# A change to a kernel

A Trainium2 kernel in raw Bass. Each change is traced through the code before it is run; then its result is given, and at the end why.

## The inputs

From the reference program:

~~~python
kernel_name = 'mk_cond_resid_d1_seqx_r2_3a38c0'
_drawn_inputs = setup_inputs
def setup_inputs(seed: int=0):
    np.random.seed(seed)
    _w = jnp.asarray
    def _rec_inputs():
        import jax
        import jax.numpy as jnp
        _rk = jax.random.key(seed)
        x = -0.0003929 + 0.9999 * jax.random.normal(jax.random.fold_in(_rk, 1), (8, 1024, 512), jnp.float32)
        _lenS = 1024 - jax.random.randint(jax.random.fold_in(_rk, 7), (8,), 0, max(1, 1024 // 4) + 1, jnp.int32)
        _lenS2 = 1024 - jax.random.randint(jax.random.fold_in(_rk, 8), (8,), 0, max(1, 1024 // 4) + 1, jnp.int32)
        itok_BxS_2_50255 = jax.random.randint(jax.random.fold_in(_rk, 11), (8, 1024), 2, 25128, jnp.int32)
        cond_1024 = -0.00920427 + 1.00102 * jax.random.normal(jax.random.fold_in(_rk, 12), (8, 512), jnp.float32)
        return (x, itok_BxS_2_50255, cond_1024)
    x, itok_BxS_2_50255, cond_1024 = _rec_inputs()
    def _L0_cond_setup():
        import jax, jax.numpy as jnp
        import numpy as np
        HASH_PRIME = 5099
        MIN_CAPACITY = 4
        key = jax.random.key(seed)
        ks = jax.random.split(key, 8)
        B, T, D, F, E = (8, 1024, 512, 1024, 16)
        return {'x': jax.random.normal(ks[0], (B, T, D), dtype=jnp.float32), 'token_ids': jax.random.randint(ks[1], (B, T), 0, 50257, dtype=jnp.int32), 'shift_state': jax.random.normal(ks[2], (B, D), dtype=jnp.float32), 'time_maa_k': jax.random.uniform(ks[3], (D,), dtype=jnp.float32), 'time_maa_r': jax.random.uniform(ks[4], (D,), dtype=jnp.float32), 'w_recept': jax.random.normal(ks[5], (D, D), dtype=jnp.float32) * 0.02, 'w_key': jax.random.normal(ks[6], (E, D, F), dtype=jnp.float32) * 0.02, 'w_value': jax.random.normal(ks[7], (E, F, D), dtype=jnp.float32) * 0.02}
    _L0_cond_all = _L0_cond_setup()
    _L0_cond_in = {k: v for k, v in _L0_cond_all.items() if k in ('time_maa_k', 'time_maa_r', 'w_recept', 'w_key', 'w_value')}
    del _L0_cond_all
    return {'x': x, 'itok_BxS_2_50255': itok_BxS_2_50255, 'cond_1024': cond_1024, 'L0_cond_time_maa_k': _L0_cond_in['time_maa_k'], 'L0_cond_time_maa_r': _L0_cond_in['time_maa_r'], 'L0_cond_w_recept': _L0_cond_in['w_recept'], 'L0_cond_w_key': _L0_cond_in['w_key'], 'L0_cond_w_value': _L0_cond_in['w_value']}
def setup_inputs(seed=0):
    import zlib
    import numpy as np
    out = dict(_drawn_inputs(seed))
    spreads = {}
    factors = {'cond_1024': 8.0, 'L0_cond_time_maa_r': 8.0, 'L0_cond_w_recept': 6.101}
    for name, (base, spread) in spreads.items():
        noise = np.random.default_rng([zlib.crc32(name.encode()), seed]).standard_normal(out[name].shape)
        drawn = base * np.exp(spread * noise) if base else spread * noise
        out[name] = jnp.asarray(drawn.astype(out[name].dtype))
    for name, factor in factors.items():
        out[name] = (out[name] * factor).astype(out[name].dtype)
    return out
~~~

## The kernel

This version passes the check below. Parts that the changes do not touch are left out, as marked.

~~~python
import math
from contextlib import ExitStack
import concourse.bass as bass
from concourse import mybir
F32 = mybir.dt.float32
F32R = mybir.dt.float32r
BF16 = mybir.dt.bfloat16
I32 = mybir.dt.int32
ALU = mybir.AluOpType
ACT = mybir.ActivationFunctionType
AX_X = mybir.AxisListType.X
HASH_PRIME = 5099
P = 128
RAW_SLOTS = 3
H_SLOTS = 3
X_SLOTS = 3
BLOCK = 32
MIX_SLOTS = 5
WARM = 8
R_BANKS = 7
HALF = 256
JB = 2
def moe_token_shift(nc, x, pairs, xs_t, ids, maa_k, maa_r, w_recept_t, w_key, w_value, out, gates):
    B, T = ids.shape
    E, D, F = w_key.shape
    N = B * T
    C = N // E
    J = N // P
    ST = C // P
    A = N // P
    G = N // C
    Q = P // BLOCK
    DQ = D // Q
    SB = C // BLOCK
    GB = T // C
    JG = J // JB
    KD, KF = D // P, F // P
    assert E & (E - 1) == 0 and E * C == N and T & (T - 1) == 0 and T % J == 0 and T % C == 0
    assert D == 512 and F == 2 * D and ST == KD == Q == 4 and KF == 8 and G == 16
    assert DQ == KD * BLOCK
    unhash = pow(HASH_PRIME, -1, E)
    CHUNK = F
    FPC = CHUNK // D
    NCH = KD + KF // FPC
    N_CONST = 8
    PE_COUNT, PE_DROP, PE_INVERT, PE_SPREAD = 12, 22, 41, 44
    DVE_ROUTE = (6, 8, 14, 16, 18, 19, 24, 25, 26, 28, 29, 30, 32, 33, 34, 36, 37, 42, 45)
    FIRST_XK = (60, 61, 62, 63)
    FIRST_KEY = (46, 49, 52, 55)
    with ExitStack() as ctx:
        def sb(name, shape, dt):
            return ctx.enter_context(nc.sbuf_tensor(name, shape, dt))
        def psum(name):
            return ctx.enter_context(nc.psum_tensor(name, [P, 512], F32))
        def sem(name):
            return ctx.enter_context(nc.semaphore(name))
        ident = sb("ident", [P, P], F32)
        maar = sb("maar", [P, KD], F32)
        keep_r = sb("keep_r", [P, KD], F32)
        warm = sb("warm", [P, 512], BF16)
        maak = sb("maak", [P, KD], F32)
        sigmoid_table = sb("sigmoid_table", [P, 1], F32)
        mask = sb("mask", [P, A], F32)
        row_tok = sb("row_tok", [P, A], I32)
        row_pair = sb("row_pair", [P, E * SB], I32)
        raw = sb("raw", [P, RAW_SLOTS, CHUNK], F32)
        gate = sb("gate", [P, ST, D], F32)
        phase1_words = []
        with ExitStack() as phase1:
            def p1(name, shape, dt=F32):
                phase1_words.append(math.prod(shape[1:]))
                return phase1.enter_context(nc.sbuf_tensor(name, shape, dt))
            xT = p1("xT", [P, X_SLOTS, KD, 1 + C])
# ... lines 74 to 78 left out
            xr_lo = p1("xr_lo", [P, 2, KD, C], F32R)
        pair_odd = sb("pair_odd", [P, SB, 2 * DQ], F32)
        wv_hi = sb("wv_hi", [P, KF, D], F32R)
        wv_lo = sb("wv_lo", [P, KF, D], F32R)
        hid = sb("hid", [P, H_SLOTS, C], F32)
        h_hi = sb("h_hi", [P, KF, C], F32R)
        h_lo = sb("h_lo", [P, KF, C], F32R)
        sb("phase1_rest", [P, sum(phase1_words) - 4 * KF * C - H_SLOTS * C - SB * 2 * DQ], F32)
        with ExitStack() as routing:
            def rt(name, shape, dt=F32):
                return routing.enter_context(nc.sbuf_tensor(name, shape, dt))
            residue = rt("residue", [P, E], I32)
            residue_b = rt("residue_b", [P, E], BF16)
            segment = rt("segment", [P, E, J], BF16)
# ... lines 93 to 96 left out
            ones = rt("ones", [P, P], BF16)
            totals = rt("totals", [P, E], BF16)
            drop_total = rt("drop_total", [P, 1], BF16)
            index_b = rt("index_b", [P, P, JB], BF16)
            index_j = rt("index_j", [P, J], BF16)
            oh_b = rt("oh_b", [P, JG, P, JB], BF16)
            oh_a = rt("oh_a", [P, JG, A, JB], BF16)
            oh_aw = rt("oh_aw", [P, JG, 2, A, JB], BF16)
            b_b = rt("b_b", [P, J], BF16)
            a_b = rt("a_b", [P, J], BF16)
            wide = {name: rt(name, [P, J], dt) for name, dt in (
                ("id_i", I32), ("id_low", I32), ("id_low_b", BF16), ("e_i", I32), ("e_f", F32),
                ("slot_keep", F32), ("within", F32), ("keep", F32), ("drop", F32), ("drop_cum", F32),
                ("drop_rank", F32), ("slot_drop", F32), ("slot_diff", F32), ("slot_i", I32),
                ("b_i", I32), ("a_i", I32), ("ones_j", F32))}
            slot_base = rt("slot_base", [P, E])
            off = rt("off", [P, E])
            filled = rt("filled", [P, E])
            empty = rt("empty", [P, E])
            empty_incl = rt("empty_incl", [P, E])
            empty_excl = rt("empty_excl", [P, E])
            lane = rt("lane", [P, 1])
            slot_pos = rt("slot_pos", [P, ST])
            select = rt("select", [P, Q, Q, BLOCK])
            lane_i = rt("lane_i", [P, 1], I32)
            quarter_i = rt("quarter_i", [P, 1], I32)
            quarter = rt("quarter", [P, 1])
            tok_j = rt("tok_j", [P, A])
            tok_f = rt("tok_f", [P, A])
        id_i = wide["id_i"][:, :]
        wk_hi = sb("wk_hi", [P, KD, F], F32R)
        wk_lo = sb("wk_lo", [P, KD, F], F32R)
        xrow = sb("xrow", [P, ST, D], F32)
        pair_even = sb("pair_even", [P, SB, 2 * DQ], F32)
        prev_t = sb("prev_t", [P, 2, C], F32)
        cur_t = sb("cur_t", [P, 2, C], F32)
        xk_hi = sb("xk_hi", [P, KD, C], F32R)
        xk_lo = sb("xk_lo", [P, KD, C], F32R)
        pair = [pair_even, pair_odd]
        acc = [psum(f"acc{i}") for i in range(R_BANKS)]
        rt_bank = psum("rt_bank")
        def r_bank(n):
            return acc[(n + (R_BANKS - G * ST % R_BANKS)) % R_BANKS]
        count_ps = rt_bank[:, 0:2 * E]
        drop_ps = rt_bank[:, 2 * E:2 * E + 1]
        inv_ps = rt_bank[:, P:P + 2 * A]
        tok_ps = rt_bank[:, 2 * P:2 * P + Q * A]
        s_ids = sem("s_ids")
        s_maar = sem("s_maar")
        s_warm = sem("s_warm")
        s_keep = sem("s_keep")
        s_x_half = sem("s_x_half")
# ... lines 149 to 158 left out
        s_gat = [sem(f"s_gat{t}") for t in range(ST)]
        s_scat = [sem(f"s_scat{t}") for t in range(ST)]
        s_zero = sem("s_zero")
        s_ident = sem("s_ident")
        s_table = sem("s_table")
        s_const = sem("s_const")
        s_index = sem("s_index")
        s_route = sem("s_route")
        s_totals = sem("s_totals")
        s_drops = sem("s_drops")
        s_count = sem("s_count")
        s_oh = sem("s_oh")
        s_inv = sem("s_inv")
        s_tok = sem("s_tok")
        s_spread = sem("s_spread")
        s_rows = sem("s_rows")
        s_wrhi = sem("s_wrhi")
        s_wrlo = sem("s_wrlo")
# ... lines 177 to 200 left out
        def _(sp):
            def load_group(g, k):
                if g >= X_SLOTS:
                    sp.wait_ge(s_mix, KD * (g - X_SLOTS) + k + 1)
                first = g * C + g // GB
                sp.dma_start(xT[:, g % X_SLOTS, k, :],
                             xs_t[k * P:(k + 1) * P, first:first + 1 + C]).then_inc(
                                 s_x[g % X_SLOTS][k], 16)
            def store_gates(g):
                for t in range(ST):
                    sp.wait_ge(s_sig, g * ST + t + 1)
                    sp.dma_start(gates[g * C + t * P:g * C + (t + 1) * P, :],
                                 gate[:, t, :]).then_inc(s_store[t], 16)
            key = w_key.rearrange("e (k p) f -> e k p f", p=P)
            value = w_value.rearrange("e (c i p) d -> e c p i d", p=P, i=FPC)
            def load_weight(n):
                e, c = divmod(n, NCH)
                if n >= RAW_SLOTS:
                    sp.wait_ge(s_wlo, n - RAW_SLOTS + 1)
                slot = raw[:, n % RAW_SLOTS, :]
                if c < KD:
                    sp.dma_start(slot, key[e, c]).then_inc(s_raw[n % RAW_SLOTS], 16)
                else:
                    sp.dma_start(slot.rearrange("p (i d) -> p i d", i=FPC),
                                 value[e, c - KD]).then_inc(s_raw[n % RAW_SLOTS], 16)
            sp.dma_start(xT[:, 0, 0, 0:1 + HALF], xs_t[0:P, 0:1 + HALF]).then_inc(s_x_half, 16)
            sp.dma_start(xT[:, 0, 0, 1 + HALF:1 + C], xs_t[0:P, 1 + HALF:1 + C]).then_inc(s_x[0][0], 16)
            sp.dma_start(wr_raw[:, 0, HALF:D], w_recept_t[0:P, HALF:D]).then_inc(s_wrec[0], 16)
            for k in range(1, KD):
                load_group(0, k)
                sp.dma_start(wr_raw[:, k, :], w_recept_t[k * P:(k + 1) * P, :]).then_inc(s_wrec[k], 16)
            for k in range(KD):
                load_group(1, k)
            sp.dma_start(id_i, ids.rearrange("b (q j) -> (b q) j", j=J)).then_inc(s_ids, 16)
            sp.dma_start(maak[:, :], maa_k[:, :]).then_inc(s_maak, 16)
            for n in range(RAW_SLOTS):
                load_weight(n)
            for k in range(KD):
                load_group(2, k)
            for g in range(G):
                if g + X_SLOTS < G:
                    for k in range(KD):
                        load_group(g + X_SLOTS, k)
                for c in range(KD):
                    if FIRST_KEY[c] // KD == g:
                        load_weight(RAW_SLOTS + c)
                store_gates(g)
            for n in range(RAW_SLOTS + KD, E * NCH):
                load_weight(n)
        @block.gpsimd
        def _(pool):
            small_ints = {"allow_small_or_imprecise_dtypes": True}
            pool.memset(warm[:, :], 0.0).then_inc(s_warm, 1)
            pool.memset(ident[:, :], 0.0).then_inc(s_zero, 1)
            pool.wait_ge(s_zero, 1)
            pool.affine_select(out=ident[:, :], in_=ident[:, :], compare_op=ALU.not_equal, fill=1.0,
                               base=0, pattern=[[-1, P]], channel_multiplier=1).then_inc(s_ident, 1)
            pool.iota(residue[:, :], [[unhash, E]], base=0, channel_multiplier=0).then_inc(s_table, 1)
            pool.wait_ge(s_maar, 16)
            pool.tensor_scalar(keep_r[:, :], maar[:, :], -1.0, 1.0, ALU.mult, ALU.add).then_inc(s_keep, 1)
            pool.memset(segment[:, :, :], 1.0).then_inc(s_zero, 1)
            pool.wait_ge(s_zero, 2)
            pool.memset(segment[:, :, 0:1], 0.0).then_inc(s_table, 1)
            pool.memset(tri[:, :], 1.0).then_inc(s_zero, 1)
            pool.memset(ones[:, :], 1.0).then_inc(s_const, 1)
            pool.wait_ge(s_zero, 3)
            pool.affine_select(out=tri[:, :], in_=tri[:, :], compare_op=ALU.is_gt, fill=0.0,
                               base=0, pattern=[[1, P]], channel_multiplier=-1).then_inc(s_const, 1)
            pool.iota(slot_base[:, :], [[C, E]], base=-1, channel_multiplier=0,
                      **small_ints).then_inc(s_const, 1)
            pool.memset(wide["ones_j"][:, :], 1.0).then_inc(s_const, 1)
            pool.iota(lane[:, :], [[0, 1]], base=0, channel_multiplier=1,
                      **small_ints).then_inc(s_const, 1)
            pool.iota(lane_i[:, :], [[0, 1]], base=0, channel_multiplier=1).then_inc(s_const, 1)
            pool.iota(slot_pos[:, :], [[P, ST]], base=0, channel_multiplier=1,
                      **small_ints).then_inc(s_const, 1)
            pool.iota(index_j[:, :], [[1, J]], base=0, channel_multiplier=0,
                      **small_ints).then_inc(s_const, 1)
            pool.iota(index_b[:, :, :], [[1, P], [0, JB]], base=0, channel_multiplier=0,
                      **small_ints).then_inc(s_index, 1)
            def gather(table, e, t, rows, dst, s):
                a = e * ST + t
                pool.indirect_dma_start(dst, None, table,
                                        bass.IndirectOffsetOnAxis(rows[:, a:a + 1], 0)).then_inc(s, 16)
            def gather_cur(e, t):
                if e > 0:
                    pool.wait_ge(s_scat[t], 16 * e)
                gather(x, e, t, row_tok, xrow[:, t, :], s_cur[t])
            def gather_gate(e, t):
                if e > 0:
                    pool.wait_ge(s_res, (e - 1) * ST + t + 1)
                gather(gates, e, t, row_tok, gate[:, t, :], s_gat[t])
            def gather_pairs(e):
                if e >= 2:
                    pool.wait_ge(s_block, 2 * KD * (e - 1))
                for i in range(SB):
                    a = e * SB + i
                    pool.indirect_dma_start(pair[e % 2][:, i, :], None, pairs,
                                            bass.IndirectOffsetOnAxis(row_pair[:, a:a + 1], 0)).then_inc(
                                                s_pair[e % 2], 16)
            def scatter(e, t):
                a = e * ST + t
                pool.wait_ge(s_res, e * ST + t + 1)
                pool.indirect_dma_start(out, bass.IndirectOffsetOnAxis(row_tok[:, a:a + 1], 0),
                                        xrow[:, t, :], None).then_inc(s_scat[t], 16)
            pool.wait_ge(s_rows, 1)
            gather_pairs(0)
            for t in range(ST):
                gather_cur(0, t)
# ... lines 310 to 330 left out
        def weight_dst(n, key, value):
            c = n % NCH
            return key[:, c, :] if c < KD else value[:, (c - KD) * FPC:(c - KD + 1) * FPC, :].rearrange(
                "p i d -> p (i d)")
        @block.scalar
        def _(act):
            def base_xr(n):
                g, k = divmod(n, KD)
                act.wait_ge(s_x[g % X_SLOTS][k], 16 * (g // X_SLOTS + 1))
                if g == 0:
                    act.wait_ge(s_keep, 1)
                if n >= MIX_SLOTS:
                    act.wait_ge(s_rlo, n - MIX_SLOTS + 1)
                act.activation(mix[:, n % MIX_SLOTS, :], xT[:, g % X_SLOTS, k, 1:1 + C], ACT.Copy,
                               scale=keep_r[:, k:k + 1]).then_inc(s_base, 1)
            def split_xr(g, k):
                n = g * KD + k
                act.wait_ge(s_mix, n + 1)
                if g >= 2:
                    if k < KD - 1:
                        act.wait_ge(s_chunk, (KD - 1) * (g - 2) + k + 1)
                    else:
                        act.wait_ge(s_R, ST * (g - 1))
                act.copy(xr_hi[:, g % 2, k, :], mix[:, n % MIX_SLOTS, :]).then_inc(s_rhi, 1)
            def sigmoids(g):
                for t in range(ST):
                    act.wait_ge(s_R, g * ST + t + 1)
                    if g > 0:
                        act.wait_ge(s_store[t], 16 * g)
                    act.activation(gate[:, t, :], r_bank(g * ST + t)[:, :], ACT.Sigmoid).then_inc(s_sig, 1)
            def split_weight(n):
                e, c = divmod(n, NCH)
                act.wait_ge(s_raw[n % RAW_SLOTS], 16 * (n // RAW_SLOTS + 1))
                if n == 0:
                    act.wait_ge(s_rows, 1)
                if e > 0 and c == 0:
                    act.wait_ge(s_U, KF * e)
                if e > 0 and c == KD:
                    act.wait_ge(s_D, ST * e)
                act.copy(weight_dst(n, wk_hi, wv_hi), raw[:, n % RAW_SLOTS, :]).then_inc(s_whi, 1)
            def split_xk(e, k):
                act.wait_ge(s_xk, e * KD + k + 1)
                if e > 0:
                    act.wait_ge(s_U, KF * e)
                act.copy(xk_hi[:, k, :], prev_t[:, k % 2, :]).then_inc(s_xhi, 1)
            def relu(n):
                act.wait_ge(s_U, n + 1)
                if n >= H_SLOTS:
                    act.wait_ge(s_hlo, n - H_SLOTS + 1)
                act.activation(hid[:, n % H_SLOTS, :], acc[n % 4][:, :], ACT.Relu).then_inc(s_relu, 1)
            def split_hidden(n):
                act.wait_ge(s_sq, n + 1)
                act.copy(h_hi[:, n % KF, :], hid[:, n % H_SLOTS, :]).then_inc(s_hhi, 1)
            def split_w_recept(k):
                act.wait_ge(s_wrec[k], 16)
                act.copy(wr_hi[:, k, :], wr_raw[:, k, :]).then_inc(s_wrhi, 1)
            act.dma_start(maar[:, :], maa_r[:, :]).then_inc(s_maar, 16)
            act.dma_start(wr_raw[:, 0, 0:HALF], w_recept_t[0:P, 0:HALF]).then_inc(s_wr_half, 16)
            act.wait_ge(s_ident, 1)
            act.activation(sigmoid_table[:, :], ident[:, 0:1], ACT.Sigmoid)
            act.wait_ge(s_wr_half, 16)
            act.copy(wr_hi[:, 0, 0:HALF], wr_raw[:, 0, 0:HALF])
            act.wait_ge(s_wrec[0], 16)
# ... lines 394 to 429 left out
        def _(dve):
            steps = [0]
            v = {name: t[:, :] for name, t in wide.items()}
            def step(ins, read_next=True):
                steps[0] += 1
                ins.then_inc(s_route, 1)
                if read_next:
                    dve.wait_ge(s_route, steps[0])
            def over_j(w):
                return w[:, :].unsqueeze(2).to_broadcast([P, w.shape[1], J])
            def over(w, n):
                return w.unsqueeze(1).to_broadcast([P, n, w.shape[1]])
            def by_group(w, n):
                return w.rearrange("p (g i) -> p g i", i=JB).unsqueeze(2).to_broadcast(
                    [P, w.shape[1] // JB, n, JB])
            def each_group(w, n):
                return w.unsqueeze(1).to_broadcast([P, n, w.shape[1], JB])
            def by_slots(w):
                return w[:, :, :].rearrange("p e j -> p j e")
            def routing():
                dve.wait_ge(s_table, 1)
                step(dve.tensor_scalar(residue[:, :], residue[:, :], E - 1, None, ALU.bitwise_and))
                step(dve.tensor_copy(residue_b[:, :], residue[:, :]), False)
                dve.wait_ge(s_ids, 16)
                step(dve.tensor_scalar(v["id_low"], v["id_i"], E - 1, None, ALU.bitwise_and))
                step(dve.tensor_copy(v["id_low_b"], v["id_low"]))
                step(dve.tensor_tensor(onehot[:, :, :], over(v["id_low_b"], E), over_j(residue_b),
                                       ALU.is_equal))
                yield
                dve.wait_ge(s_table, 2)
                dve.wait_ge(s_const, N_CONST)
                step(dve.tensor_tensor_scan(cum[:, :, :].rearrange("p e j -> p (e j)"),
                                            segment[:, :, :].rearrange("p e j -> p (e j)"),
                                            onehot[:, :, :].rearrange("p e j -> p (e j)"), 0.0,
                                            ALU.mult, ALU.add))
                dve.tensor_copy(totals[:, :], cum[:, :, J - 1]).then_inc(s_totals, 1)
                step(dve.tensor_scalar(v["e_i"], v["id_low"], HASH_PRIME % E, None, ALU.mult))
                step(dve.tensor_scalar(v["e_i"], v["e_i"], E - 1, None, ALU.bitwise_and))
                step(dve.tensor_copy(v["e_f"], v["e_i"]), False)
                yield
                dve.wait_ge(s_count, 1)
                step(dve.tensor_tensor(off[:, :], count_ps[:, 0:E], slot_base[:, :], ALU.add), False)
# ... lines 472 to 476 left out
                step(dve.tensor_tensor_scan(empty_incl[:, :], v["ones_j"][:, 0:E], empty[:, :], 0.0,
                                            ALU.mult, ALU.add))
# ... lines 479 to 482 left out
                step(dve.scalar_tensor_tensor(v["within"], v["e_f"], -float(C), v["slot_keep"],
                                              ALU.mult, ALU.add))
                step(dve.tensor_scalar(v["drop"], v["within"], float(C), None, ALU.is_ge))
                step(dve.tensor_tensor_scan(v["drop_cum"], v["ones_j"], v["drop"], 0.0, ALU.mult,
                                            ALU.add))
                dve.tensor_copy(drop_total[:, :], v["drop_cum"][:, J - 1:J]).then_inc(s_drops, 1)
                step(dve.tensor_scalar(v["keep"], v["within"], float(C), None, ALU.is_lt), False)
                yield
                dve.wait_ge(s_count, 2)
                step(dve.tensor_scalar(v["drop_rank"], v["drop_cum"], drop_ps[:, 0:1], -1.0,
                                       ALU.add, ALU.add))
                step(dve.tensor_tensor(prod[:, :, :], over(v["drop_rank"], E), over_j(empty_excl),
                                       ALU.is_ge))
                yield
                step(dve.tensor_tensor(prod[:, :, :], prod[:, :, :], over_j(filled), ALU.mult))
                yield
                step(dve.tensor_reduce(v["slot_drop"], by_slots(prod), AX_X, ALU.add))
                yield
                step(dve.tensor_tensor(v["slot_drop"], v["slot_drop"], v["drop_rank"], ALU.add))
                step(dve.tensor_tensor(v["slot_diff"], v["slot_keep"], v["slot_drop"], ALU.subtract))
                step(dve.tensor_tensor(v["slot_diff"], v["slot_diff"], v["keep"], ALU.mult))
                step(dve.tensor_tensor(v["slot_i"], v["slot_diff"], v["slot_drop"], ALU.add))
                step(dve.tensor_scalar(v["a_i"], v["slot_i"], P.bit_length() - 1, None,
                                       ALU.logical_shift_right), False)
                step(dve.tensor_scalar(v["b_i"], v["slot_i"], P - 1, None, ALU.bitwise_and))
                step(dve.tensor_copy(a_b[:, :], v["a_i"]), False)
                step(dve.tensor_copy(b_b[:, :], v["b_i"]))
                yield
                dve.wait_ge(s_index, 1)
                for q in range(4):
                    js = slice(q * J // 4, (q + 1) * J // 4)
                    gs = slice(q * JG // 4, (q + 1) * JG // 4)
                    step(dve.tensor_tensor(oh_b[:, gs, :, :], by_group(b_b[:, js], P),
                                           each_group(index_b[:, :, :], JG // 4), ALU.is_equal), q == 3)
                    yield
                step(dve.tensor_tensor(oh_a[:, :, :, :], by_group(a_b[:, :], A),
                                       each_group(index_b[:, 0:A, :], JG), ALU.is_equal))
                yield
                step(dve.tensor_scalar(oh_aw[:, :, 0, :, :], oh_a[:, :, :, :], lane[:, 0:1], None,
                                       ALU.mult), False)
                yield
                dve.tensor_tensor(oh_aw[:, :, 1, :, :], oh_a[:, :, :, :], by_group(index_j[:, :], A),
                                  ALU.mult).then_inc(s_oh, 1)
                step(dve.tensor_tensor(mask[:, :].rearrange("p (e t) -> p e t", t=ST),
                                       slot_pos[:, :].unsqueeze(1).to_broadcast([P, E, ST]),
                                       filled[:, :].unsqueeze(2).to_broadcast([P, E, ST]), ALU.is_lt),
                     False)
                yield
                dve.wait_ge(s_ident, 1)
                step(dve.tensor_copy(select[:, :, :, :],
                                     ident[:, :].rearrange("p (b r) -> p b r", b=Q).unsqueeze(2)
                                     .to_broadcast([P, Q, Q, BLOCK])), False)
                dve.wait_ge(s_inv, 1)
                step(dve.tensor_copy(tok_j[:, :], inv_ps[:, A:2 * A]))
                dve.scalar_tensor_tensor(tok_f[:, :], inv_ps[:, 0:A], float(J), tok_j[:, :],
                                         ALU.mult, ALU.add).then_inc(s_tok, 1)
                dve.wait_ge(s_tok, 1)
                step(dve.tensor_copy(row_tok[:, :], tok_f[:, :]))
                step(dve.tensor_scalar(quarter_i[:, :], lane_i[:, :], BLOCK.bit_length() - 1, None,
                                       ALU.logical_shift_right))
                step(dve.tensor_copy(quarter[:, :], quarter_i[:, :]))
                yield
                dve.wait_ge(s_spread, 1)
                dve.tensor_scalar(row_pair[:, :].rearrange("p (a b) -> p b a", b=Q),
                                  tok_ps[:, :].rearrange("p (b a) -> p b a", b=Q), float(Q),
                                  quarter[:, 0:1], ALU.mult, ALU.add).then_inc(s_rows, 1)
                yield
            def mix_xr(g, k):
                n = g * KD + k
                slot = mix[:, n % MIX_SLOTS, :]
                dve.wait_ge(s_base, n)
                dve.scalar_tensor_tensor(slot, xT[:, g % X_SLOTS, k, 0:C], maar[:, k:k + 1], slot,
                                         ALU.mult, ALU.add).then_inc(s_mix, 1)
            def split_xr(n):
                g, k = divmod(n, KD)
                dve.wait_ge(s_rhi, n)
                dve.tensor_tensor(xr_lo[:, g % 2, k, :], mix[:, n % MIX_SLOTS, :],
                                  xr_hi[:, g % 2, k, :].bitcast(F32), ALU.subtract).then_inc(s_rlo, 1)
            def split_weight(n):
                dve.wait_ge(s_whi, n + 1)
                dve.tensor_tensor(weight_dst(n, wk_lo, wv_lo), raw[:, n % RAW_SLOTS, :],
                                  weight_dst(n, wk_hi, wv_hi).bitcast(F32), ALU.subtract).then_inc(s_wlo, 1)
            def mix_xk(e, c):
# ... lines 566 to 571 left out
                for half, dst in enumerate((prev, cur)):
                    first = half * DQ + c * BLOCK
                    dve.transpose(dst.rearrange("p (s r) -> p s r", r=BLOCK),
                                  pair[e % 2][:, :, first:first + BLOCK]).then_inc(s_block, 1)
                dve.wait_ge(s_block, 2 * n + 2)
                dve.tensor_tensor(prev, prev, cur, ALU.subtract).then_inc(s_xdiff, 1)
                dve.wait_ge(s_xdiff, n + 1)
                dve.scalar_tensor_tensor(prev, prev, maak[:, c:c + 1], cur,
                                         ALU.mult, ALU.add).then_inc(s_xk, 1)
            def split_xk(e, k):
                dve.wait_ge(s_xhi, e * KD + k + 1)
                dve.tensor_tensor(xk_lo[:, k, :], prev_t[:, k % 2, :], xk_hi[:, k, :].bitcast(F32),
                                  ALU.subtract).then_inc(s_xlo, 1)
            def square(n):
                dve.wait_ge(s_relu, n + 1)
                h = hid[:, n % H_SLOTS, :]
                dve.tensor_tensor(h, h, h, ALU.mult).then_inc(s_sq, 1)
            def split_hidden(n):
                dve.wait_ge(s_hhi, n + 1)
                dve.tensor_tensor(h_lo[:, n % KF, :], hid[:, n % H_SLOTS, :],
                                  h_hi[:, n % KF, :].bitcast(F32), ALU.subtract).then_inc(s_hlo, 1)
            def result(e, t):
                n = e * ST + t
                dve.wait_ge(s_D, n + 1)
                dve.wait_ge(s_gat[t], 16 * (e + 1))
                dve.wait_ge(s_cur[t], 16 * (e + 1))
                dve.scalar_tensor_tensor(gate[:, t, :], acc[t][:, :], mask[:, n:n + 1], gate[:, t, :],
                                         ALU.mult, ALU.mult).then_inc(s_y, 1)
                dve.wait_ge(s_y, n + 1)
                dve.tensor_tensor(xrow[:, t, :], gate[:, t, :], xrow[:, t, :], ALU.add).then_inc(s_res, 1)
            def first_xr():
                halves = (slice(0, HALF), slice(HALF, C))
# ... lines 604 to 608 left out
                for i, h in enumerate(halves):
                    dve.wait_ge(s_diff, i + 1)
                    dve.scalar_tensor_tensor(xr_hi[:, 0, 0, h], mix[:, 0, h], maar[:, 0:1], here[i],
                                             ALU.mult, ALU.add).then_inc(s_hi_half, 1)
                dve.wait_ge(s_wrhi, 1)
                dve.tensor_tensor(wr_lo[:, 0, :], wr_raw[:, 0, :], wr_hi[:, 0, :].bitcast(F32),
                                  ALU.subtract).then_inc(s_wrlo, 1)
                dve.wait_ge(s_hi_half, 2)
                dve.scalar_tensor_tensor(mix[:, 0, :], mix[:, 0, :], maar[:, 0:1], xT[:, 0, 0, 1:1 + C],
                                         ALU.mult, ALU.add).then_inc(s_mix, 1)
                dve.wait_ge(s_mix, 1)
                dve.tensor_tensor(xr_lo[:, 0, 0, :], mix[:, 0, :], xr_hi[:, 0, 0, :].bitcast(F32),
# ... lines 621 to 683 left out
        def _(pe):
            def triple(bank, hi, lo, m_hi, m_lo, first, last):
                pe.matmul(bank[:, :], hi, m_hi, start=first, stop=False)
                pe.matmul(bank[:, :], hi, m_lo, start=False, stop=False)
                return pe.matmul(bank[:, :], lo, m_hi, start=False, stop=last)
            def warm_up():
                pe.wait_ge(s_warm, 1)
                for i in range(WARM):
                    pe.matmul(acc[0][:, :], warm[:, 0:P], warm[:, :], start=True, stop=True)
            def first_receptance(k):
                pe.wait_ge(s_wrhi, k + 1)
                if k > 0:
                    pe.wait_ge(s_rhi, k)
                for t in range(ST):
                    if k == 0 and t % 2 == 0:
                        pe.wait_ge(s_hi_half, 1 + t // 2)
                    pe.matmul(r_bank(t)[:, :], xr_hi[:, 0, k, t * P:(t + 1) * P], wr_hi[:, k, :],
                              start=(k == 0), stop=False)
                pe.wait_ge(s_wrlo, k + 1)
                for t in range(ST):
                    pe.matmul(r_bank(t)[:, :], xr_hi[:, 0, k, t * P:(t + 1) * P], wr_lo[:, k, :],
                              start=False, stop=False)
                pe.wait_ge(s_rlo, k + 1)
                for t in range(ST):
                    mm = pe.matmul(r_bank(t)[:, :], xr_lo[:, 0, k, t * P:(t + 1) * P], wr_hi[:, k, :],
                                   start=False, stop=False)
                mm.then_inc(s_chunk, 1)
            def receptance(g, k):
                pe.wait_ge(s_rlo, g * KD + k + 1)
                if g == 0:
                    pe.wait_ge(s_wrlo, k + 1)
                for t in range(ST):
                    n = g * ST + t
                    if k == 0 and n >= R_BANKS:
                        pe.wait_ge(s_sig, n - R_BANKS + 1)
                    rows = slice(t * P, (t + 1) * P)
                    mm = triple(r_bank(n), xr_hi[:, g % 2, k, rows], xr_lo[:, g % 2, k, rows],
                                wr_hi[:, k, :], wr_lo[:, k, :], k == 0, k == KD - 1)
                    if k == KD - 1:
                        mm.then_inc(s_R, 1)
                    elif t == ST - 1:
                        mm.then_inc(s_chunk, 1)
            def count():
                pe.wait_ge(s_totals, 1)
                pe.matmul(count_ps[:, 0:E], tri[:, :], totals[:, :], start=True, stop=True)
                pe.matmul(count_ps[:, E:2 * E], ones[:, :], totals[:, :], start=True,
                          stop=True).then_inc(s_count, 1)
            def count_drops():
                pe.wait_ge(s_drops, 1)
                pe.matmul(drop_ps[:, 0:1], tri[:, :], drop_total[:, :], start=True,
                          stop=True).then_inc(s_count, 1)
            def invert():
                pe.wait_ge(s_oh, 1)
                for j in range(J):
                    jg, i = divmod(j, JB)
                    mm = pe.matmul(inv_ps[:, 0:2 * A], oh_b[:, jg, :, i],
                                   oh_aw[:, jg, :, :, i].rearrange("p h a -> p (h a)"),
                                   start=(j == 0), stop=(j == J - 1))
                mm.then_inc(s_inv, 1)
            def spread():
                pe.wait_ge(s_tok, 1)
                for b in range(Q):
                    mm = pe.matmul(tok_ps[:, b * A:(b + 1) * A],
                                   select[:, b, :, :].rearrange("p q r -> p (q r)"), tok_f[:, :],
                                   start=True, stop=True)
                mm.then_inc(s_spread, 1)
            def up(e, m):
                n = e * KF + m
                if m >= 4:
                    pe.wait_ge(s_relu, n - 3)
                elif e == 0:
                    pe.wait_ge(s_sig, G * ST - R_BANKS + m + 1)
                else:
                    pe.wait_ge(s_y, (e - 1) * ST + m + 1)
                cols = slice(m * P, (m + 1) * P)
                for k in range(KD):
                    if m == 0:
                        pe.wait_ge(s_wlo, e * NCH + k + 1)
                        pe.wait_ge(s_xlo, e * KD + k + 1)
                    mm = triple(acc[m % 4], wk_hi[:, k, cols], wk_lo[:, k, cols], xk_hi[:, k, :],
                                xk_lo[:, k, :], k == 0, k == KD - 1)
                mm.then_inc(s_U, 1)
            def down(e, t):
                pe.wait_ge(s_relu, e * KF + 5 + t)
                rows = slice(t * P, (t + 1) * P)
                for k in range(KF):
                    if t == 0:
                        if k % FPC == 0:
                            pe.wait_ge(s_wlo, e * NCH + KD + k // FPC + 1)
                        pe.wait_ge(s_hlo, e * KF + k + 1)
                    mm = triple(acc[t], h_hi[:, k, rows], h_lo[:, k, rows], wv_hi[:, k, :], wv_lo[:, k, :],
                                k == 0, k == KF - 1)
                mm.then_inc(s_D, 1)
            warm_up()
            for g in range(G):
                for k in range(KD):
                    if g == 0 and k < KD - 1:
                        first_receptance(k)
                    else:
                        receptance(g, k)
                    for part, at in ((count, PE_COUNT), (count_drops, PE_DROP),
                                     (invert, PE_INVERT), (spread, PE_SPREAD)):
                        if g * KD + k == at:
                            part()
            for e in range(E):
                for m in range(KF):
# ... lines 790 to 792 left out
def kernel(**inputs):
# ... lines 794 to 800 left out
    B, T, D = x.shape
    E, _, F = w_key.shape
    xs = _np.concatenate([cond[:, None, :], x], axis=1)
    q, c, r = P // BLOCK, D // P, BLOCK
    arrays = {
        "x": _np.ascontiguousarray(x).reshape(B * T, D),
# ... lines 807 to 820 left out
    args = [nc.dram_tensor(name, a.shape, _mybir.dt.from_np(a.dtype), kind="ExternalInput").ap()
            for name, a in arrays.items()]
    out = nc.dram_tensor("out", (B * T, D), _mybir.dt.float32, kind="ExternalOutput").ap()
    gates = nc.dram_tensor("gates", (B * T, D), _mybir.dt.float32, kind="Internal").ap()
# ... lines 825 to 828 left out
~~~

## The check

Each version is built for the chip and then run in the instruction-level simulator with its race detector on. The run must end, and the outputs must be finite and agree with the reference within bounds. A version can fail by a data race, a semaphore race, a deadlock, NaN or inf, wrong values, a read of memory that it has not written, or a refusal by the build. The simulator fills memory that was never written with NaN and refuses most reads of bytes that still belong to an earlier tile. The race detector takes semaphore waits and drains, with what follows from them, as order. Queue order serves between TensorE's matmuls and transposes, except in the row-tile case below; on another engine it does not order a compute instruction's write after an earlier compute instruction's read, whatever the distance. It also counts as data races, when nothing orders them, two engines on one PSUM bank and 32-partition quadrant, reads included; two matmuls from different row tiles of one tiling mode into one bank and quadrant; and two Pool instructions in which different Q7 cores both read or both write the same 16 partitions, the cores being counted from each operand's start partition. A wait on an engine's compute instruction covers its earlier compute instructions. Most reads of SBUF or PSUM bytes last written under another tensor's name are refused, padding included.

## Change 1, to the kernel above

~~~diff
--- before.py
+++ after.py
@@ -19,7 +19,6 @@
 WARM = 8
 R_BANKS = 7
 HALF = 256
-JB = 2
 def moe_token_shift(nc, x, pairs, xs_t, ids, maa_k, maa_r, w_recept_t, w_key, w_value, out, gates):
     B, T = ids.shape
     E, D, F = w_key.shape
@@ -33,7 +32,6 @@
     DQ = D // Q
     SB = C // BLOCK
     GB = T // C
-    JG = J // JB
     KD, KF = D // P, F // P
     assert E & (E - 1) == 0 and E * C == N and T & (T - 1) == 0 and T % J == 0 and T % C == 0
     assert D == 512 and F == 2 * D and ST == KD == Q == 4 and KF == 8 and G == 16
@@ -42,9 +40,9 @@
     CHUNK = F
     FPC = CHUNK // D
     NCH = KD + KF // FPC
-    N_CONST = 8
-    PE_COUNT, PE_DROP, PE_INVERT, PE_SPREAD = 12, 22, 41, 44
-    DVE_ROUTE = (6, 8, 14, 16, 18, 19, 24, 25, 26, 28, 29, 30, 32, 33, 34, 36, 37, 42, 45)
+    N_CONST = 6
+    PE_COUNT, PE_DROP = 12, 19
+    DVE_ROUTE = (6, 8, 14, 15, 16, 17, 21, 22, 23, 24, 56)
     FIRST_XK = (60, 61, 62, 63)
     FIRST_KEY = (46, 49, 52, 55)
     with ExitStack() as ctx:
@@ -54,7 +52,6 @@
             return ctx.enter_context(nc.psum_tensor(name, [P, 512], F32))
         def sem(name):
             return ctx.enter_context(nc.semaphore(name))
-        ident = sb("ident", [P, P], F32)
         maar = sb("maar", [P, KD], F32)
         keep_r = sb("keep_r", [P, KD], F32)
         warm = sb("warm", [P, 512], BF16)
@@ -97,32 +94,23 @@
             ones = rt("ones", [P, P], BF16)
             totals = rt("totals", [P, E], BF16)
             drop_total = rt("drop_total", [P, 1], BF16)
-            index_b = rt("index_b", [P, P, JB], BF16)
-            index_j = rt("index_j", [P, J], BF16)
-            oh_b = rt("oh_b", [P, JG, P, JB], BF16)
-            oh_a = rt("oh_a", [P, JG, A, JB], BF16)
-            oh_aw = rt("oh_aw", [P, JG, 2, A, JB], BF16)
-            b_b = rt("b_b", [P, J], BF16)
-            a_b = rt("a_b", [P, J], BF16)
+            tok_id = rt("tok_id", [P, J], I32)
+            tok_q = rt("tok_q", [P, Q * A], I32)
             wide = {name: rt(name, [P, J], dt) for name, dt in (
                 ("id_i", I32), ("id_low", I32), ("id_low_b", BF16), ("e_i", I32), ("e_f", F32),
                 ("slot_keep", F32), ("within", F32), ("keep", F32), ("drop", F32), ("drop_cum", F32),
                 ("drop_rank", F32), ("slot_drop", F32), ("slot_diff", F32), ("slot_i", I32),
-                ("b_i", I32), ("a_i", I32), ("ones_j", F32))}
+                ("b_i", I32), ("a_i", I32), ("place", I32), ("ones_j", F32))}
             slot_base = rt("slot_base", [P, E])
             off = rt("off", [P, E])
             filled = rt("filled", [P, E])
             empty = rt("empty", [P, E])
             empty_incl = rt("empty_incl", [P, E])
             empty_excl = rt("empty_excl", [P, E])
-            lane = rt("lane", [P, 1])
             slot_pos = rt("slot_pos", [P, ST])
-            select = rt("select", [P, Q, Q, BLOCK])
             lane_i = rt("lane_i", [P, 1], I32)
             quarter_i = rt("quarter_i", [P, 1], I32)
             quarter = rt("quarter", [P, 1])
-            tok_j = rt("tok_j", [P, A])
-            tok_f = rt("tok_f", [P, A])
         id_i = wide["id_i"][:, :]
         wk_hi = sb("wk_hi", [P, KD, F], F32R)
         wk_lo = sb("wk_lo", [P, KD, F], F32R)
@@ -139,8 +127,7 @@
             return acc[(n + (R_BANKS - G * ST % R_BANKS)) % R_BANKS]
         count_ps = rt_bank[:, 0:2 * E]
         drop_ps = rt_bank[:, 2 * E:2 * E + 1]
-        inv_ps = rt_bank[:, P:P + 2 * A]
-        tok_ps = rt_bank[:, 2 * P:2 * P + Q * A]
+        slot_tok = nc.dram_tensor("slot_tok", (N, 1), I32, kind="Internal").ap()
         s_ids = sem("s_ids")
         s_maar = sem("s_maar")
         s_warm = sem("s_warm")
@@ -159,18 +146,15 @@
         s_gat = [sem(f"s_gat{t}") for t in range(ST)]
         s_scat = [sem(f"s_scat{t}") for t in range(ST)]
         s_zero = sem("s_zero")
-        s_ident = sem("s_ident")
         s_table = sem("s_table")
         s_const = sem("s_const")
-        s_index = sem("s_index")
         s_route = sem("s_route")
         s_totals = sem("s_totals")
         s_drops = sem("s_drops")
         s_count = sem("s_count")
-        s_oh = sem("s_oh")
-        s_inv = sem("s_inv")
+        s_place = sem("s_place")
+        s_put = [sem(f"s_put{i}") for i in range(4)]
         s_tok = sem("s_tok")
-        s_spread = sem("s_spread")
         s_rows = sem("s_rows")
         s_wrhi = sem("s_wrhi")
         s_wrlo = sem("s_wrlo")
@@ -251,33 +235,24 @@
         def _(pool):
             small_ints = {"allow_small_or_imprecise_dtypes": True}
             pool.memset(warm[:, :], 0.0).then_inc(s_warm, 1)
-            pool.memset(ident[:, :], 0.0).then_inc(s_zero, 1)
-            pool.wait_ge(s_zero, 1)
-            pool.affine_select(out=ident[:, :], in_=ident[:, :], compare_op=ALU.not_equal, fill=1.0,
-                               base=0, pattern=[[-1, P]], channel_multiplier=1).then_inc(s_ident, 1)
             pool.iota(residue[:, :], [[unhash, E]], base=0, channel_multiplier=0).then_inc(s_table, 1)
             pool.wait_ge(s_maar, 16)
             pool.tensor_scalar(keep_r[:, :], maar[:, :], -1.0, 1.0, ALU.mult, ALU.add).then_inc(s_keep, 1)
             pool.memset(segment[:, :, :], 1.0).then_inc(s_zero, 1)
-            pool.wait_ge(s_zero, 2)
+            pool.wait_ge(s_zero, 1)
             pool.memset(segment[:, :, 0:1], 0.0).then_inc(s_table, 1)
             pool.memset(tri[:, :], 1.0).then_inc(s_zero, 1)
             pool.memset(ones[:, :], 1.0).then_inc(s_const, 1)
-            pool.wait_ge(s_zero, 3)
+            pool.wait_ge(s_zero, 2)
             pool.affine_select(out=tri[:, :], in_=tri[:, :], compare_op=ALU.is_gt, fill=0.0,
                                base=0, pattern=[[1, P]], channel_multiplier=-1).then_inc(s_const, 1)
             pool.iota(slot_base[:, :], [[C, E]], base=-1, channel_multiplier=0,
                       **small_ints).then_inc(s_const, 1)
             pool.memset(wide["ones_j"][:, :], 1.0).then_inc(s_const, 1)
-            pool.iota(lane[:, :], [[0, 1]], base=0, channel_multiplier=1,
-                      **small_ints).then_inc(s_const, 1)
             pool.iota(lane_i[:, :], [[0, 1]], base=0, channel_multiplier=1).then_inc(s_const, 1)
             pool.iota(slot_pos[:, :], [[P, ST]], base=0, channel_multiplier=1,
                       **small_ints).then_inc(s_const, 1)
-            pool.iota(index_j[:, :], [[1, J]], base=0, channel_multiplier=0,
-                      **small_ints).then_inc(s_const, 1)
-            pool.iota(index_b[:, :, :], [[1, P], [0, JB]], base=0, channel_multiplier=0,
-                      **small_ints).then_inc(s_index, 1)
+            pool.iota(tok_id[:, :], [[1, J]], base=0, channel_multiplier=J).then_inc(s_zero, 1)
             def gather(table, e, t, rows, dst, s):
                 a = e * ST + t
                 pool.indirect_dma_start(dst, None, table,
@@ -303,6 +278,18 @@
                 pool.wait_ge(s_res, e * ST + t + 1)
                 pool.indirect_dma_start(out, bass.IndirectOffsetOnAxis(row_tok[:, a:a + 1], 0),
                                         xrow[:, t, :], None).then_inc(s_scat[t], 16)
+            pool.wait_ge(s_zero, 3)
+            pool.wait_ge(s_place, 1)
+            for j in range(J):
+                pool.indirect_dma_start(slot_tok, bass.IndirectOffsetOnAxis(wide["place"][:, j:j + 1], 0),
+                                        tok_id[:, j:j + 1], None).then_inc(s_put[j % 4], 16)
+            for i in range(4):
+                pool.wait_ge(s_put[i], 16 * J // 4)
+            for q in range(Q):
+                lanes = slice(q * BLOCK, (q + 1) * BLOCK)
+                pool.dma_start(tok_q[lanes, :].rearrange("r (b a) -> r b a", b=Q),
+                               slot_tok.rearrange("(b r a) o -> r b (a o)", b=Q, r=BLOCK)).then_inc(s_tok, 16)
+            pool.dma_start(row_tok[:, :], slot_tok.rearrange("(p a) o -> p (a o)", p=P)).then_inc(s_tok, 16)
             pool.wait_ge(s_rows, 1)
             gather_pairs(0)
             for t in range(ST):
@@ -386,8 +373,8 @@
                 act.copy(wr_hi[:, k, :], wr_raw[:, k, :]).then_inc(s_wrhi, 1)
             act.dma_start(maar[:, :], maa_r[:, :]).then_inc(s_maar, 16)
             act.dma_start(wr_raw[:, 0, 0:HALF], w_recept_t[0:P, 0:HALF]).then_inc(s_wr_half, 16)
-            act.wait_ge(s_ident, 1)
-            act.activation(sigmoid_table[:, :], ident[:, 0:1], ACT.Sigmoid)
+            act.wait_ge(s_warm, 1)
+            act.activation(sigmoid_table[:, :], warm[:, 0:1], ACT.Sigmoid)
             act.wait_ge(s_wr_half, 16)
             act.copy(wr_hi[:, 0, 0:HALF], wr_raw[:, 0, 0:HALF])
             act.wait_ge(s_wrec[0], 16)
@@ -439,11 +426,6 @@
                 return w[:, :].unsqueeze(2).to_broadcast([P, w.shape[1], J])
             def over(w, n):
                 return w.unsqueeze(1).to_broadcast([P, n, w.shape[1]])
-            def by_group(w, n):
-                return w.rearrange("p (g i) -> p g i", i=JB).unsqueeze(2).to_broadcast(
-                    [P, w.shape[1] // JB, n, JB])
-            def each_group(w, n):
-                return w.unsqueeze(1).to_broadcast([P, n, w.shape[1], JB])
             def by_slots(w):
                 return w[:, :, :].rearrange("p e j -> p j e")
             def routing():
@@ -505,46 +487,19 @@
                 step(dve.tensor_scalar(v["a_i"], v["slot_i"], P.bit_length() - 1, None,
                                        ALU.logical_shift_right), False)
                 step(dve.tensor_scalar(v["b_i"], v["slot_i"], P - 1, None, ALU.bitwise_and))
-                step(dve.tensor_copy(a_b[:, :], v["a_i"]), False)
-                step(dve.tensor_copy(b_b[:, :], v["b_i"]))
-                yield
-                dve.wait_ge(s_index, 1)
-                for q in range(4):
-                    js = slice(q * J // 4, (q + 1) * J // 4)
-                    gs = slice(q * JG // 4, (q + 1) * JG // 4)
-                    step(dve.tensor_tensor(oh_b[:, gs, :, :], by_group(b_b[:, js], P),
-                                           each_group(index_b[:, :, :], JG // 4), ALU.is_equal), q == 3)
-                    yield
-                step(dve.tensor_tensor(oh_a[:, :, :, :], by_group(a_b[:, :], A),
-                                       each_group(index_b[:, 0:A, :], JG), ALU.is_equal))
-                yield
-                step(dve.tensor_scalar(oh_aw[:, :, 0, :, :], oh_a[:, :, :, :], lane[:, 0:1], None,
-                                       ALU.mult), False)
-                yield
-                dve.tensor_tensor(oh_aw[:, :, 1, :, :], oh_a[:, :, :, :], by_group(index_j[:, :], A),
-                                  ALU.mult).then_inc(s_oh, 1)
+                dve.scalar_tensor_tensor(v["place"], v["b_i"], A, v["a_i"], ALU.mult,
+                                         ALU.add).then_inc(s_place, 1)
                 step(dve.tensor_tensor(mask[:, :].rearrange("p (e t) -> p e t", t=ST),
                                        slot_pos[:, :].unsqueeze(1).to_broadcast([P, E, ST]),
                                        filled[:, :].unsqueeze(2).to_broadcast([P, E, ST]), ALU.is_lt),
                      False)
-                yield
-                dve.wait_ge(s_ident, 1)
-                step(dve.tensor_copy(select[:, :, :, :],
-                                     ident[:, :].rearrange("p (b r) -> p b r", b=Q).unsqueeze(2)
-                                     .to_broadcast([P, Q, Q, BLOCK])), False)
-                dve.wait_ge(s_inv, 1)
-                step(dve.tensor_copy(tok_j[:, :], inv_ps[:, A:2 * A]))
-                dve.scalar_tensor_tensor(tok_f[:, :], inv_ps[:, 0:A], float(J), tok_j[:, :],
-                                         ALU.mult, ALU.add).then_inc(s_tok, 1)
-                dve.wait_ge(s_tok, 1)
-                step(dve.tensor_copy(row_tok[:, :], tok_f[:, :]))
                 step(dve.tensor_scalar(quarter_i[:, :], lane_i[:, :], BLOCK.bit_length() - 1, None,
                                        ALU.logical_shift_right))
                 step(dve.tensor_copy(quarter[:, :], quarter_i[:, :]))
                 yield
-                dve.wait_ge(s_spread, 1)
+                dve.wait_ge(s_tok, 16 * (Q + 1))
                 dve.tensor_scalar(row_pair[:, :].rearrange("p (a b) -> p b a", b=Q),
-                                  tok_ps[:, :].rearrange("p (b a) -> p b a", b=Q), float(Q),
+                                  tok_q[:, :].rearrange("p (b a) -> p b a", b=Q), float(Q),
                                   quarter[:, 0:1], ALU.mult, ALU.add).then_inc(s_rows, 1)
                 yield
             def mix_xr(g, k):
@@ -732,21 +687,6 @@
                 pe.wait_ge(s_drops, 1)
                 pe.matmul(drop_ps[:, 0:1], tri[:, :], drop_total[:, :], start=True,
                           stop=True).then_inc(s_count, 1)
-            def invert():
-                pe.wait_ge(s_oh, 1)
-                for j in range(J):
-                    jg, i = divmod(j, JB)
-                    mm = pe.matmul(inv_ps[:, 0:2 * A], oh_b[:, jg, :, i],
-                                   oh_aw[:, jg, :, :, i].rearrange("p h a -> p (h a)"),
-                                   start=(j == 0), stop=(j == J - 1))
-                mm.then_inc(s_inv, 1)
-            def spread():
-                pe.wait_ge(s_tok, 1)
-                for b in range(Q):
-                    mm = pe.matmul(tok_ps[:, b * A:(b + 1) * A],
-                                   select[:, b, :, :].rearrange("p q r -> p (q r)"), tok_f[:, :],
-                                   start=True, stop=True)
-                mm.then_inc(s_spread, 1)
             def up(e, m):
                 n = e * KF + m
                 if m >= 4:
@@ -781,8 +721,7 @@
                         first_receptance(k)
                     else:
                         receptance(g, k)
-                    for part, at in ((count, PE_COUNT), (count_drops, PE_DROP),
-                                     (invert, PE_INVERT), (spread, PE_SPREAD)):
+                    for part, at in ((count, PE_COUNT), (count_drops, PE_DROP)):
                         if g * KD + k == at:
                             part()
             for e in range(E):
~~~

### Trace

1. The diff, in order:
- `JB`, `JG` go.
- `N_CONST` 8→6. `PE_DROP` 22→19, and `PE_INVERT`, `PE_SPREAD` go. `DVE_ROUTE` shrinks from 19 entries to 11, ending at 56 instead of 45. `FIRST_XK` and `FIRST_KEY` keep their values.
- `ident`, `index_b`, `index_j`, `oh_b`, `oh_a`, `oh_aw`, `b_b`, `a_b`, `lane`, `select`, `tok_j`, `tok_f` go. `tok_id`, `tok_q` and `place` arrive.
- `inv_ps`, `tok_ps` go. DRAM `slot_tok` (8192, 1) I32 arrives.
- `s_ident`, `s_index`, `s_oh`, `s_inv`, `s_spread` go. `s_place`, `s_put[4]` arrive, and `s_tok` changes producer.
- Pool: the ident and index fills go, `s_zero` thresholds fall by one, and `tok_id` is filled. 64 scatters, four `tok_q` loads and one `row_tok` load are added.
- ACT: the table warm-up reads `warm` under `s_warm`.
- DVE: one-hots are replaced by `place`, and `row_pair` reads `tok_q` after `s_tok`.
- PE: `invert` and `spread` go.

2. Sizes: N=8192, C=512, J=A=64, G=16, Q=4, BLOCK=32, KD=4, NCH=4+8/2=8.

3. Constants. `s_const` increments come from ones 1, tri 2, slot_base 3, ones_j 4, lane_i 5, slot_pos 6. That equals `N_CONST = 6`. `s_zero`: segment 1, tri 2, tok_id 3, and the waits 1, 2, 3 each follow their own fill. `warm` is written by the memset that increments `s_warm`, so the ACT read is covered.

4. Is the index arithmetic right? Slot s has a=s>>7, b=s&127, and `place`=64b+a. Slot 0 gives 0, slot 129 (a=1, b=1) gives 65, slot 8191 (a=63, b=127) gives 8191. `tok_id[p,j]`=64p+j matches the layout of `ids`. The `row_tok` load gives row p, column a = `slot_tok[64p+a]`, the token of slot 128a+p, which is what `tok_f` held. `tok_q[32q+r, 64b+a]` reads `slot_tok[(32b+r)*64+a]`, which is what `select` spread. For b=3, r=31, a=63 that is 8191, in bounds. The largest `row_pair` value, 4*8191+3, stays below 2^24, where the Vector engine page of the Trainium skill calls integers exact. Values close.

5. Is `place` ordered? `b_i` goes through `step` with its wait, and `a_i` is issued earlier on the same engine, so that wait covers it. The increment of `s_place` rides on the write itself. Pool waits `s_place` 1 and `s_zero` 3 before the first scatter. Integer operands in SBUF are legal on Vector. The immediate `A` is an int, as `HASH_PRIME % E` is in a neighbouring op.

6. Can a read of `slot_tok` overtake the scatters? j=0 increments `s_put[0]`, j=31 `s_put[3]`, j=63 `s_put[3]`; each semaphore receives 16 DMAs × 16 = 256. The waits ask `16 * J // 4` = 256, the full total, so partial completions of several in-flight DMAs cannot satisfy them. The Trainium skill's DMA page demands exactly this: the full increment, not queue order. Kept tokens and dropped tokens filling empty slots give 8192 distinct places, so no scatters share an element.

7. Consumers. `s_tok` gets Q+1=5 DMAs, 80 in all, and DVE waits 80. Then `row_pair` increments `s_rows`; Pool waits it before gathering, which also covers `row_tok`. PE: `count_drops` after step 19 sits two below DVE's entry 21, as 22 sat below 24. Data for the new path closes.

8. Which routing segment runs at which step? Printed yields in the old generator: onehot, e_f, keep, first prod, second prod, slot_drop, b_b, four in the q loop, oh_a, oh_aw half, mask, quarter, row_pair: 16. `DVE_ROUTE` had 19 entries, so three yields lie in the lines left out. The change drops eight (b_b, four, oh_a, oh_aw, mask): 19−8=11, the new length. So the tenth segment, with `place`, belongs to entry 24. The eleventh, with `dve.wait_ge(s_tok, 16 * (Q + 1))` and the increment of `s_rows`, belongs to entry 56. Formerly `s_rows` came at 45.

9. Does anything before step 56 need `s_rows`? On ACT, `split_weight(0)` has `if n == 0: act.wait_ge(s_rows, 1)`, because `wk_hi` lies over the routing tensors. It then increments `s_whi`. On DVE, `split_weight(0)` has `dve.wait_ge(s_whi, n + 1)`, then increments `s_wlo`. `FIRST_KEY = (46, 49, 52, 55)` names the steps of the first four key chunks. Old order: rows at 45, first chunk at 46. New order: first chunk at 46, rows at 56.

10. DVE runs its stream in order. If its `split_weight(0)` stands at step 46, it waits `s_whi` ≥ 1. ACT's `split_weight(0)` waits `s_rows` ≥ 1. The only increment of `s_rows` is DVE's own, at step 56, behind the blocked wait. That is a closed cycle DVE → ACT → DVE. The ACT and DVE lines that place `split_weight` are left out, so the exact step rests on the constant's use elsewhere.

11. SP shows that use: `if FIRST_KEY[c] // KD == g: load_weight(RAW_SLOTS + c)`. 46//4=11, so in g=11 SP calls `load_weight(3)`, which waits `s_wlo` ≥ 3−3+1 = 1, before `store_gates(11)`. In g=12 `load_weight(4)` wants 2; in g=13 `load_weight(5)` and `(6)` want 3 and 4. Step 56 is g=14, k=0.

12. With SP held at g=11, group 14 of x is already requested (11+3). The stores stop progress. ACT `sigmoids(12)` waits `s_store` ≥ 16*12 = 192, which needs `store_gates(11)`. PE at group 13, t=3 has n=55 and waits `s_sig` ≥ 49, the first sigmoid of group 12. So the pipeline has very little reach past group 12 even if the DVE chunk stood later than 46. The printed constants agree with the cycle of step 10.

13. Would a slow or fast schedule matter? No. The missing increment is behind a wait on the same in-order engine, so scatter speed does not change it. Pool's own chain needs only entry 24 and finishes freely, but `s_rows` is not Pool's to raise.

14. Forecast. The riskiest new data access, the reload of `slot_tok`, is closed by the four waits of 256. The schedule constants are not closed: `s_rows` moves to 56 while key chunks remain at 46 to 55, each needing it. The expected first failure is a hang, with ACT waiting on `s_rows`, DVE on `s_whi` and SP on `s_wlo`. The remaining doubt is the unseen placement lines.

Verdict before the run: it deadlocks (chance of passing: 8 in 100).

### Result

The version deadlocked.

~~~text
DeadlockException: Deadlock detected!
simulate(): machine quiescent with 53 timeline(s) still parked — deadlock:
  core 0 I-259: parked on SemWait { wait: SyncWait { sync_type: semaphore, id: 170, ant_name: Some("s_wlo"), wait_mode: sem_ge_imm, wait_value: Some(1), wait_reg: None }, receive_overhead_ns: 0 }
  core 0 I-2771: parked on SemWait { wait: SyncWait { sync_type: semaphore, id: 159, ant_name: Some("s_rows"), wait_mode: sem_ge_imm, wait_value: Some(1), wait_reg: None }, receive_overhead_ns: 8 }
  core 0 I-4310: parked on SemWait { wait: SyncWait { sync_type: semaphore, id: 169, ant_name: Some("s_whi"), wait_mode: sem_ge_imm, wait_value: Some(1), wait_reg: None }, receive_overhead_ns: 7 }
[cut]
~~~

## Trying a fix

Steps 9 to 11 found it: in the cut message, `s_wlo`, `s_rows` and `s_whi` are each parked at 1, matching SP's `load_weight(3)`, ACT's `split_weight(0)` and DVE's `split_weight(0)`. `DVE_ROUTE` must put its last segment before `FIRST_KEY`'s 46.

~~~diff
--- before.py
+++ after.py
@@ -43,5 +43,5 @@
     N_CONST = 6
     PE_COUNT, PE_DROP = 12, 19
-    DVE_ROUTE = (6, 8, 14, 15, 16, 17, 21, 22, 23, 24, 56)
+    DVE_ROUTE = (6, 8, 14, 15, 16, 17, 21, 22, 23, 24, 45)
     FIRST_XK = (60, 61, 62, 63)
     FIRST_KEY = (46, 49, 52, 55)
~~~

With 45, `s_rows` again comes before the first key chunk at 46. The segment waits `s_tok` at 80, which Pool reaches from `s_place` at entry 24 without needing DVE's later steps, so no new cycle forms. The tuple keeps 11 entries and no allocation changes. The remaining risk is a fault in the scatter and reload path that the hang hid, such as a race on `slot_tok` or wrong indices; the trace's arithmetic and full waits speak against it. Chance of passing: 87 in 100.

The patched version passed the check.

The run confirms that the last segment at 45 ends the hang and that no second fault was hidden; the patched version was not run on a chip. The patch cures the fault and gives up the slack up to 56: DVE now waits for `s_tok` at 45. "must put" is too strong: moving `FIRST_KEY` beyond 56 is another place, untested. The placement of DVE's `split_weight(0)` rests on left-out lines.

## Why change 1 failed

The deciding rule comes from the code: a wait never ends when what it waits for needs, directly or through other engines, an increment that stands only behind that wait in the same in-order stream. Before the change the last routing segment, at 45, stood just ahead of the first key chunk, at 46, and that protected these lines.

A chip would hang as well (not run): the Trainium skill's page on debugging hangs lists unsatisfiable semaphore waits as a cause.

The trace in hindsight. The forecast was right. Steps 8 to 10 decided it and hold, and the recounts of steps 11 and 12 hold too. Steps 8 and 10 leaned on left-out lines: the three unseen yields and the placement of `split_weight`. The parked waits settle the doubt left open in step 14 as far as the order goes: DVE met `split_weight(0)` before its last routing segment. They do not show the exact step. The trace named no second fault, and the patched version, which passed, showed none; that agrees with steps 3 to 7 on the new data path.

To carry over. When a change moves the segment that raises a semaphore later in an engine's interleaving schedule, list every wait on that semaphore. Follow each through other engines, to see whether the same engine needs its result before the new position.
